# A change to a kernel

A Trainium2 kernel in raw Bass. Each change is traced through the code before it is run; then its result is given, and at the end why.

## The inputs

From the reference program:

~~~python
kernel_name = 'mk_decoder_preln_d1_seqx_r8_b0f0e4'
~~~

The reference program's inputs, by name, type and shape:

~~~text
x: float32 [64, 64, 128]
ctx_1024: float32 [64, 64, 128]
L0_attn_Wv: float32 [128, 128]
L0_attn_bv: float32 [128]
L0_attn_Wo: float32 [128, 128]
L0_attn_bo: float32 [128]
L0_ffn_router_w: float32 [7, 128]
L0_ffn_routing_bias: float32 [7]
L0_ffn_sw1: float32 [352, 128]
L0_ffn_sw2: float32 [128, 352]
L0_ffn_sw3: float32 [352, 128]
L0_ffn_ew1: float32 [7, 352, 128]
L0_ffn_ew2: float32 [7, 128, 352]
L0_ffn_ew3: float32 [7, 352, 128]
~~~

## The kernel

This version passes the check below. Parts that the changes do not touch are left out, as marked.

~~~python
from contextlib import ExitStack
import concourse.bass as bass
from concourse import mybir
P = 128
D = 128
S = 64
B = 64
H = 16
DK = D // H
NB = P // S
U = B // NB
G = 2
HG = H // G
HP = H // 2
E = 7
NE = E + 1
I = 352
NTOK = B * S
CH = 3
LAST = I - (CH - 1) * P
SLOTS = (NTOK + E * (P - 1)) // P
NROW = 4
ROW = 2 * D + 2
WT, TOK = 2 * D, 2 * D + 1
RING = 8
CHUNK = 4
VW = 2 * 2 * DK
K_DIRECT = RING // CHUNK
NOWHERE = 1.0e6
EPS = 1e-5
KNEE = 8.0
Q_KNEE = 1.0 + 2.718281828459045 ** -KNEE
F32 = mybir.dt.float32
I32 = mybir.dt.int32
ALU = mybir.AluOpType
ACT = mybir.ActivationFunctionType
AX = mybir.AxisListType
def build(nc, x, ctxk, ctxv, wv, bv, wo, bo, rw, rb, wup, wdn, ident, hmask, tri, small, tokens, out):
    ctx = ExitStack()
    with ctx:
        def sb(name, shape, dt=F32):
            return ctx.enter_context(nc.sbuf_tensor(name, shape, dt))
        sems = {}
        def sem(name):
            if name not in sems:
                sems[name] = ctx.enter_context(nc.semaphore(name))
            return sems[name]
        ring = sb("ring", [P, RING * (NB * HG * S + 2 * 2 * P)])
        kx = ring[:, 0:RING * NB * HG * S].rearrange("p (u b h k) -> p u b h k", u=RING, b=NB, h=HG)
        vx = ring[:, RING * NB * HG * S:].rearrange("p (u c) -> p u c", u=RING)
        hs_all = ring[:, 0:SLOTS * ROW].rearrange("p (s c) -> p s c", s=SLOTS)
        x_all = sb("x_all", [P, U, D])
        h_all = sb("h_all", [P, U, D])
        hT_all = sb("hT_all", [P, U, D])
        wup_sb = sb("wup_sb", [P, NE, 2 * I])
        wdn_sb = sb("wdn_sb", [P, NE, CH, D])
        wv_sb = sb("wv_sb", [P, D])
        wo_sb = sb("wo_sb", [P, D])
        rw_sb = sb("rw_sb", [P, E])
# ... lines 60 to 75 left out
        nowhere_row = sb("nowhere_row", [P, ROW])
# ... lines 77 to 83 left out
        NORM = {"s": 0, "p": 1, "x": 2}
# ... lines 85 to 98 left out
        bank = [ctx.enter_context(nc.psum_tensor(f"bank{i}", [P, 512], F32)) for i in range(8)]
        ps_s = {"s": [bank[0], bank[1]], "x": [bank[2], bank[3]]}
        ps_o = {"s": bank[4], "x": bank[5]}
        ps_wT = {k: ps_o[k][:, 0:G * P].rearrange("p (g q) -> p g q", g=G) for k in "sx"}
        ps_w = {k: ps_o[k][:, G * P:] for k in "sx"}
        ps_xT = ps_pT = ps_hT = bank[6][:, 0:P]
        ps_v = bank[6][:, P:2 * P]
        ps_qT = ps_oT = ps_wo = ps_bias = bank[7][:, 0:P]
        ps_r = bank[6][:, 512 - U * E:].rearrange("p (u e) -> p u e", e=E)
        rowb = [sb(f"rowb{i}", [P, ROW]) for i in range(NROW)]
        place = [sb(f"place{i}", [P, 1], I32) for i in range(NROW)]
        token = [sb(f"token{i}", [P, 1], I32) for i in range(NROW)]
        yrow = [sb(f"yrow{i}", [P, D]) for i in range(NROW)]
        fx = [sb(f"fx{i}", [P, D]) for i in range(2)]
        fhT = [sb(f"fhT{i}", [P, D]) for i in range(2)]
        wtile = [sb(f"wtile{i}", [P, 2 * I]) for i in range(2)]
        gT = [sb(f"gT{i}", [P, CH, P]) for i in range(2)]
        ps_gate = [bank[0], bank[1]]
        ps_up = [bank[2], bank[3]]
        ps_y = [bank[6][:, 0:D], bank[7][:, 0:D]]
        ps_fhT = [bank[4][:, 0:P], bank[5][:, 0:P]]
        rt = {n: sb(f"rt_{n}", [P, U, E]) for n in ("l", "cl", "q", "pr", "t", "ml", "key", "eq", "oh")}
        r1 = {n: sb(f"r1_{n}", [P, U]) for n in ("max", "win", "q", "p", "tw", "rtw", "c1", "pos")}
        meta = sb("meta", [P, U, 2])
        et = {n: sb(f"et_{n}", [P, E, U]) for n in ("pad", "incl", "pos", "cmp")}
        e1 = {n: sb(f"e1_{n}", [P, E]) for n in ("n", "tiles", "ctiles")}
        se_cmp = sb("se_cmp", [P, SLOTS, E])
        se_f = sb("se_f", [P, SLOTS])
        slot_expert = sb("slot_expert", [P, SLOTS], I32)
        ps_pre, ps_tot = bank[4][:, 0:E * U], bank[4][:, E * U:2 * E * U]
        load = lambda eng, dst, src, name: eng.dma_start(dst, src).then_inc(sem(name), 16)
        def at(unit):
            return unit + 1
        def steps(eng, body, n, head, tail, turn=2):
            for t in range(head):
                body(t, t % turn)
            with eng.Fori(0, (n - head - tail) // turn) as i:
                for k in range(turn):
                    body(i * turn + (head + k), (head + k) % turn)
            for t in range(n - tail, n):
                body(t, t % turn)
        DELAY = {"n": 0, "p": 1, "s": 2, "o": 3, "x": 4, "y": 5, "r": 6}
        px_turn = lambda t: t + 1
        def phase_a(body):
            for t in range(U + 6):
                u = {k: t - d for k, d in DELAY.items()}
                body(t, u, lambda k: 0 <= u[k] < U)
        def wait_apart(eng, *waits):
            waits = [(name, value if isinstance(value, int) else eng.snap(eng.to_reg(value))) for name, value in waits]
            eng.wait_ge(sem("ready"), 1)
            for name, value in waits:
                eng.wait_ge(sem(name), value)
        def expert_of(s, engine):
            return nc.values_load_multi_w_load_instructions(
                slot_expert[0:1, s:s + 1] if isinstance(s, int) else slot_expert[0:1, bass.ds(s, 1)],
                engines=[engine], min_val=0, max_val=E - 1,
                skip_runtime_bounds_check_because="a count of 0/1 comparisons, clamped to E - 1 by DVE")[1][0]
        def early_unit(u):
            return isinstance(u, int) and u < 2
        def first_unit(u):
            return isinstance(u, int) and u < 1
        block = ctx.enter_context(nc.Block())
        o_dram = nc.dram_tensor("attention_out", (U, NB, H, S, DK), F32, kind="Internal").ap()
        o_rows = o_dram.rearrange("u b h q d -> (u b h q d)").rearrange("(u p c) -> u p c", p=P, c=D)
        hs_dram = nc.dram_tensor("sorted_rows", (SLOTS * P, ROW), F32, kind="Internal").ap()
        hs_tiles = hs_dram.rearrange("(s p) c -> p s c", p=P)
        kpack = nc.dram_tensor("cross_keys", (S, U, NB, D), F32, kind="Internal").ap()
        xv = x.rearrange("(u p) d -> p u d", p=P)
        @block.sync
        def _(sp):
            load(sp, x_all[:, 0:2, :], xv[:, 0:2, :], "l_x0")
            load(sp, id_sb[:], ident, "l_first")
            load(sp, wv_sb[:], wv, "l_first")
# ... lines 172 to 192 left out
            def cross_values(u):
                if u >= RING:
                    sp.wait_ge(sem("x_pv"), G * (u - RING + 1))
                for h2 in range(2):
                    rows = slice(S * h2, S * (h2 + 1))
                    load(sp, vx[rows, u % RING, :].rearrange("p (a e) -> p a e", e=VW)[:, :, DK * h2:DK * (h2 + 1)],
                         ctxv[rows, u, :].rearrange("p (a d) -> p a d", d=DK), f"l_vx{u % RING}")
            def keys_of_step(t, heads):
                c, q = t // CHUNK, t % CHUNK
                if c < 2 and q == 0:
                    sp.wait_ge(sem(f"kx_zero{c}"), 1)
                if c >= 2 and q == 0:
                    sp.wait_ge(sem("x_sc"), CHUNK * (c - 1))
                    sp.wait_ge(sem(f"k_packed{c // 2}"), 16 * NB)
                cross_keys(c, heads)
            def body(t, u, live):
# ... lines 209 to 229 left out
                    load(sp, tok_sb[:], tokens, "l_router")
                    load(sp, tri_sb[:], tri, "l_router")
                if t % CHUNK == CHUNK - 1 or t == U + 4:
                    rows = min(CHUNK, SLOTS - t // CHUNK * CHUNK)
                    load(sp, hs_tiles[:, t // CHUNK * CHUNK:t // CHUNK * CHUNK + rows, :],
                         nowhere_row[:, :].unsqueeze(1).broadcast_to([P, rows, ROW]), "prefilled")
            sp.wait_ge(sem("nowhere"), 1)
            phase_a(body)
            for n in range(NROW):
                sp.wait_ge(sem(f"b_sent{n}"), 16 * (U // NROW))
            load(sp, hs_all[:, 0, :], hs_tiles[:, 0, :], "c_row0")
            load(sp, hs_all[:, 1, :], hs_tiles[:, 1, :], "c_row1")
            with sp.Fori(0, (SLOTS - 2) // 2) as i:
                for k in range(2):
                    sp.wait_ge(sem(f"c_row{k}"), i * 16 + 16)
                    load(sp, hs_all[:, i * 2 + (2 + k), :], hs_tiles[:, i * 2 + (2 + k), :], f"c_row{k}")
        N_FIRST, N_SECOND, N_ROUTER = 16 * 4, 16 * 4, 16 * 4
        V_UNIT = 16 * 2
        def keys_landed(c):
            return sum(16 * H * (1 if d >= K_DIRECT else NB) for d in range(c % 2, c + 1, 2))
        @block.gpsimd
        def _(pool):
            nc.gpsimd.memset(mhalf[:], -0.5).then_inc(sem("ready"), 1)
            for i in range(2):
                nc.gpsimd.memset(mv[i][:], 1.0).then_inc(sem("mv_set"), 1)
            nc.gpsimd.memset(nowhere_row[:, 0:TOK], 0.0)
            nc.gpsimd.memset(nowhere_row[:, TOK:ROW], NOWHERE).then_inc(sem("nowhere"), 1)
            nc.gpsimd.memset(et["pad"][:], 0.0).then_inc(sem("pad_zero"), 1)
            sums_of = lambda v, h2: v[S * h2:S * (h2 + 1), :].rearrange("p (a s e) -> p a s e", s=2, e=2 * DK)[
                :, :, 1, DK * h2:DK * (h2 + 1)]
            for i in range(2):
                nc.gpsimd.memset(v_s[i][:], 0.0).then_inc(sem("v_zero"), 1)
            pool.wait_ge(sem("v_zero"), 2)
            for i in range(2):
                for h2 in range(2):
                    nc.gpsimd.memset(sums_of(v_s[i], h2), 1.0).then_inc(sem("v_ones"), 1)
            pool.wait_ge(sem("v_ones"), 4)
            pool.wait_ge(sem("ready"), 1)
            def normed(k, t, u, dst, free):
                i = t % 2
                if free is not None and u >= 1:
                    pool.wait_ge(sem(free), u)
                nc.gpsimd.tensor_scalar(dst, x_all[:, u, :], nmean[i][:, NORM[k]:NORM[k] + 1], rs[i][:, NORM[k]:NORM[k] + 1],
                                        ALU.add, ALU.mult).then_inc(sem(f"{k}_xn"), 1)
            def body(t, u, live):
                i = t % 2
                pool.wait_ge(sem("mv_set"), 2)
                if live("o"):
                    if u["o"] == 0:
                        pool.wait_ge(sem("obias"), 1)
                    pool.wait_ge(sem("p_xn"), at(u["o"]))
                    nc.gpsimd.tensor_tensor(x_all[:, u["o"], :], x_all[:, u["o"], :], obias[:], ALU.add).then_inc(sem("p_xb"), 1)
                if live("x"):
                    pool.wait_ge(sem("s_mv"), at(u["x"]))
# ... lines 284 to 287 left out
                if live("n") or live("r"):
                    if live("n"):
                        pool.wait_ge(sem("p_mv"), at(u["n"]))
                    if live("r"):
                        pool.wait_ge(sem("x_mv"), at(u["r"]))
                    nc.gpsimd.tensor_scalar(ve[:, 1:3], mv[i][:, 1:3, 1], EPS, None, ALU.add).then_inc(sem("px_ve"), 1)
                    if u["n"] >= 2:
                        pool.wait_ge(sem("p_xn"), min(u["n"] - 1, U))
                    if u["r"] >= 2:
                        pool.wait_ge(sem("x_xn"), u["r"] - 1)
                    nc.gpsimd.tensor_scalar(nmean[i][:, 1:3], mv[i][:, 1:3, 0], -1.0, None, ALU.mult).then_inc(sem("px_mean"), 1)
                    pool.wait_ge(sem("px_ve"), px_turn(t))
                    nc.gpsimd.tensor_tensor(rs[i][:, 1:3], ve[:, 1:3], mhalf[:], ALU.pow).then_inc(sem("px_rs"), 1)
                if live("x"):
                    pool.wait_ge(sem("s_mv"), at(u["x"]))
                    nc.gpsimd.tensor_scalar(ve[:, 0:1], mv[i][:, 0, 1:2], EPS, float(DK), ALU.add, ALU.mult).then_inc(sem("s_ve"), 1)
                if live("n") or live("r"):
                    pool.wait_ge(sem("px_rs"), px_turn(t))
# ... lines 306 to 308 left out
                if live("x"):
                    if u["x"] >= 2:
                        pool.wait_ge(sem("x_exp"), G * (u["x"] - 1))
                    pool.wait_ge(sem("s_ve"), at(u["x"]))
                    nc.gpsimd.tensor_tensor(rs[i][:, 0:1], ve[:, 0:1], mhalf[:, 0:1], ALU.pow).then_inc(sem("s_rs"), 1)
                if live("r"):
                    normed("x", t, u["r"], h_all[:, u["r"], :], None)
                if live("p"):
# ... lines 317 to 319 left out
                    nc.gpsimd.tensor_tensor(
                        k_s[:], pT[:].rearrange("p (b k) -> p b k", b=NB).unsqueeze(2).broadcast_to([P, NB, HG, S]),
                        hmask_sb[:, 0:HG].unsqueeze(1).unsqueeze(3).broadcast_to([P, NB, HG, S]), ALU.mult).then_inc(sem("s_khd"), 1)
                if live("y"):
                    pool.wait_ge(sem("x_on"), at(u["y"]))
                    nc.gpsimd.tensor_tensor(x_all[:, u["y"], :], x_all[:, u["y"], :],
                                            on["x"][:].rearrange("p a c d -> p (a c d)"), ALU.add).then_inc(sem("x_x"), 1)
                if t == 1:
                    nc.gpsimd.memset(vx[:, :, :], 0.0).then_inc(sem("vx_zero"), 1)
                    pool.wait_ge(sem("vx_zero"), 1)
                    for h2 in range(2):
                        nc.gpsimd.memset(sums_of(vx[:, :, :].rearrange("p u c -> p (u c)"), h2), 1.0).then_inc(sem("vx_ready"), 1)
                    pool.wait_ge(sem("vx_ready"), 2)
                if t == 2:
                    nc.gpsimd.memset(kx[:, CHUNK:RING, :, :, :], 0.0).then_inc(sem("kx_zero1"), 1)
                    nc.gpsimd.memset(wdn_sb[0:P - LAST, :, CH - 1, :], 0.0).then_inc(sem("overlap_zero"), 1)
                    pool.wait_ge(sem("overlap_zero"), 1)
            phase_a(body)
            pool.wait_ge(sem("prefilled"), 16 * ((SLOTS + CHUNK - 1) // CHUNK))
            def send(n, p):
                wait_apart(pool, ("f_y", at(n)))
                pool.indirect_dma_start(
                    out=hs_dram, out_offset=bass.IndirectOffsetOnAxis(ap=place[p][:, 0:1], axis=0),
                    in_=rowb[p][:, :], in_offset=None).then_inc(sem(f"b_sent{p}"), 16)
            steps(pool, send, U, 0, 0, turn=NROW)
            def put(s, p):
                wait_apart(pool, ("f_y", at(s + U)))
                pool.indirect_dma_start(
                    out=out, out_offset=bass.IndirectOffsetOnAxis(ap=token[p][:, 0:1], axis=0),
                    in_=yrow[p][:, :], in_offset=None,
                    bounds_check=NTOK - 1, oob_is_err=False).then_inc(sem(f"c_put{p}"), 16)
            steps(pool, put, SLOTS, 0, SLOTS % NROW, turn=NROW)
            for q in range(NROW):
                pool.wait_ge(sem(f"c_put{q}"), 16 * len(range(q, SLOTS, NROW)))
        @block.tensor
        def _(pe):
            pe.wait_ge(sem("l_first"), N_FIRST)
            pe.wait_ge(sem("v_ones"), 4)
            def scores(k, u, q, keys):
                if u >= 1:
                    pe.wait_ge(sem(f"{k}_prT"), G * u)
                for g, b in ((0, 0), (1, 1), (0, 1), (1, 0)):
                    last = nc.tensor.matmul(ps_s[k][g][S * b:S * (b + 1), :], q[S * g:S * (g + 1), S * b:S * (b + 1)],
                                            keys[S * g:S * (g + 1), b, :, :].rearrange("p h k -> p (h k)"),
                                            start=True, stop=True)
                last.then_inc(sem(f"{k}_sc"), 1)
            def turn(k, u, g):
                pe.wait_ge(sem(f"{k}_exp"), G * u + g + 1)
                for i in range(4):
                    last = nc.tensor.transpose(ps_s[k][g][:, i * P:(i + 1) * P],
                                               pr[k][:, g, 2 * i:2 * i + 2, :].rearrange("p h k -> p (h k)"), id_sb[:])
                last.then_inc(sem(f"{k}_turn"), 1)
            def weigh(k, u, g, values):
                pe.wait_ge(sem(f"{k}_prT"), G * u + g + 1)
                if g == 0 and u >= 1:
                    pe.wait_ge(sem(f"{k}_on"), u)
                for b in range(NB):
                    for i in range(4):
                        pair = NB * (4 * g + i) + b
                        last = nc.tensor.matmul(ps_wT[k][VW * i:VW * (i + 1), g, S * b:S * (b + 1)],
                                                values[:, VW * pair:VW * (pair + 1)],
                                                prT[k][:, g, i, S * b:S * (b + 1)], start=True, stop=True,
                                                tile_position=(0, VW * i))
                last.then_inc(sem(f"{k}_pv"), 1)
            def turn_back(k, u):
                pe.wait_ge(sem(f"{k}_oe"), at(u))
                for g in range(G):
                    last = nc.tensor.transpose(ps_w[k][:, P * g:P * (g + 1)], oT[k][:, g, :], id_sb[:])
                last.then_inc(sem(f"{k}_ot"), 1)
            def body(t, u, live):
# ... lines 390 to 430 left out
                if live("r"):
                    pe.wait_ge(sem("x_xn"), at(u["r"]))
                    pe.wait_ge(sem("p_v"), min(u["r"] + 6, U))
                    pe.wait_ge(sem("p_pT"), min(u["r"] + 6, U))
                    nc.tensor.transpose(ps_hT, h_all[:, u["r"], :], id_sb[:]).then_inc(sem("r_hT"), 1)
                if live("y"):
                    turn_back("x", u["y"])
# ... lines 438 to 464 left out
            def up(n, p, weights, tokens):
                for ps, first, done in ((ps_gate, 0, "f_gate"), (ps_up, I, "f_up")):
                    for c in range(CH):
                        start = first + min(c * P, I - P)
                        last = nc.tensor.matmul(ps[p][:, c * P:(c + 1) * P], weights[:, start:start + P], tokens,
                                                start=True, stop=True)
                    last.then_inc(sem(done), 1)
            def down(n, p, expert):
                pe.wait_ge(sem("f_g"), at(n))
                if not early_unit(n):
                    pe.wait_ge(sem("f_y"), at(n) - 2)
                for c in range(CH):
                    last = nc.tensor.matmul(ps_y[p], gT[p][:, c, :], wdn_sb[:, expert, c, :], start=(c == 0), stop=(c == CH - 1))
                last.then_inc(sem("f_down"), 1)
            def shared_up(n, p):
                up(n, p, wup_sb[:, E, :], hT_all[:, n, :])
            def shared(n, p):
                down(n, p, E)
                if not (isinstance(n, int) and n + 2 >= U):
                    shared_up(n + 2, p)
            shared_up(0, 0)
            shared_up(1, 1)
            pe.wait_ge(sem("l_router"), N_ROUTER)
            pe.wait_ge(sem("chosen"), 1)
            by_et = rt["oh"][:].rearrange("p u e -> p e u")
            nc.tensor.matmul(ps_pre, tri_sb[:, 0, :], by_et, start=True, stop=True)
            nc.tensor.matmul(ps_tot, tri_sb[:, 1, :], by_et, start=True, stop=True).then_inc(sem("counted"), 1)
            steps(pe, shared, U, 4, 2)
            def to_hT(s, p):
                pe.wait_ge(sem("c_fx"), at(s))
                if not early_unit(s):
                    pe.wait_ge(sem("f_hT"), at(s) - 2)
                nc.tensor.transpose(ps_fhT[p], fx[p][:], id_sb[:]).then_inc(sem("c_hT"), 1)
            def routed_up(s, p):
                pe.wait_ge(sem("c_w"), at(s))
                pe.wait_ge(sem("f_hT"), at(s))
                up(s + U, p, wtile[p][:], fhT[p][:])
            def routed(s, p):
                tail = isinstance(s, int)
                down(s + U, p, expert_of(s, mybir.EngineType.PE))
                if not (tail and s + 3 >= SLOTS):
                    to_hT(s + 3, 1 - p)
                if not (tail and s + 2 >= SLOTS):
                    routed_up(s + 2, p)
            pe.wait_ge(sem("experts"), 1)
            to_hT(0, 0)
            to_hT(1, 1)
            routed_up(0, 0)
            to_hT(2, 0)
            routed_up(1, 1)
            steps(pe, routed, SLOTS, 2, 4)
        @block.scalar
        def _(act):
            act.wait_ge(sem("ready"), 1)
            nc.scalar.activation(warm[:], mhalf[:, 0:1], ACT.Exp)
            act.wait_ge(sem("v_ones"), 4)
            def exp(k, t, u, g):
                act.wait_ge(sem(f"{k}_sub"), G * u + g + 1)
                if k == "x":
                    act.wait_ge(sem("s_rs"), at(u))
                nc.scalar.activation(pr[k][:, g, :, :], pr[k][:, g, :, :], ACT.Exp,
                                     scale=rs[t % 2][:, 0:1] if k == "x" else float(DK) ** -0.5).then_inc(sem(f"{k}_exp"), 1)
            def turned(k, u, g):
                act.wait_ge(sem(f"{k}_turn"), G * u + g + 1)
                if u >= 1:
                    act.wait_ge(sem(f"{k}_pv"), G * (u - 1) + g + 1)
                nc.scalar.copy(prT[k][:, g, :, :].rearrange("p i q -> p (i q)"), ps_s[k][g][:, :]).then_inc(sem(f"{k}_prT"), 1)
            def evicted(k, u):
                act.wait_ge(sem(f"{k}_pv"), G * at(u))
                if u >= 1:
                    act.wait_ge(sem(f"{k}_ot"), u)
                nc.scalar.copy(oT[k][:], ps_wT[k]).then_inc(sem(f"{k}_oe"), 1)
# ... lines 537 to 602 left out
            phase_a(body)
            def silu(n, p):
                act.wait_ge(sem("f_gate"), at(n))
                if not early_unit(n):
                    act.wait_ge(sem("f_down"), at(n) - 2)
                nc.scalar.activation(gT[p][:].rearrange("p c q -> p (c q)"), ps_gate[p][:, 0:CH * P],
                                     ACT.Silu).then_inc(sem("f_act"), 1)
            act.wait_ge(sem("clipped"), 1)
            nc.scalar.activation(rt["q"][:], rt["cl"][:], ACT.Exp, scale=-1.0).then_inc(sem("exped"), 1)
            steps(act, silu, U, 2, 0)
            def tile_weights(s, p):
                act.wait_ge(sem("f_up"), at(s + U) - 2)
                nc.scalar.copy(wtile[p][:], wup_sb[:, expert_of(s, mybir.EngineType.Activation), :]).then_inc(sem("c_w"), 1)
            def routed_hT(s, p):
                act.wait_ge(sem("c_hT"), at(s))
                act.wait_ge(sem("f_up"), at(s + U) - 2)
                nc.scalar.copy(fhT[p][:], ps_fhT[p]).then_inc(sem("f_hT"), 1)
            def routed(s, p):
                if not (isinstance(s, int) and s + 1 >= SLOTS):
                    silu(s + (U + 1), 1 - p)
                if not (isinstance(s, int) and s + 3 >= SLOTS):
                    routed_hT(s + 3, 1 - p)
                    tile_weights(s + 3, 1 - p)
            act.wait_ge(sem("experts"), 1)
            tile_weights(0, 0)
            tile_weights(1, 1)
            routed_hT(0, 0)
            routed_hT(1, 1)
            silu(U, 0)
            routed_hT(2, 0)
            tile_weights(2, 0)
            steps(act, routed, SLOTS, 3, 3)
        @block.vector
        def _(dve):
            done = [0]
            def link(ins):
                done[0] += 1
                ins.then_inc(sem("chain"), 1)
                dve.wait_ge(sem("chain"), done[0])
            nc.vector.memset(kx[:, 0:CHUNK, :, :, :], 0.0).then_inc(sem("kx_zero0"), 1)
            def moments(k, u):
                if u >= 1:
                    dve.wait_ge(sem(f"{k}_mv"), u)
                nc.vector.bn_stats(st[k][:], x_all[:, u, :]).then_inc(sem(f"{k}_st"), 1)
            def mean_variance(k, t, u):
                dve.wait_ge(sem(f"{k}_st"), at(u))
                dve.wait_ge(sem("mv_set"), 2)
                if k == "s" and u >= 2:
                    dve.wait_ge(sem("s_ve"), u - 1)
                    dve.wait_ge(sem("s_xn"), u - 1)
                if k != "s" and t >= 2:
                    dve.wait_ge(sem("px_ve"), px_turn(t - 2))
                    dve.wait_ge(sem("px_mean"), px_turn(t - 2))
                nc.vector.bn_aggr(mv[t % 2][:, NORM[k], :], st[k][:]).then_inc(sem(f"{k}_mv"), 1)
            def scores_of(k, g):
                return ps_s[k][g][:, :].rearrange("p (h k) -> p h k", h=HG)
            def maximum(k, u, g):
                if g == 0:
                    dve.wait_ge(sem(f"{k}_sc"), at(u))
                nc.vector.tensor_reduce(mx[k][:, g, :], scores_of(k, g), AX.X, ALU.max).then_inc(sem(f"{k}_mx"), 1)
            def soften(k, u, g):
                dve.wait_ge(sem(f"{k}_mx"), G * u + g + 1)
                if u >= 1:
                    dve.wait_ge(sem(f"{k}_turn"), G * (u - 1) + g + 1)
                nc.vector.tensor_tensor(pr[k][:, g, :, :], scores_of(k, g), mx[k][:, g, :].unsqueeze(2).broadcast_to([P, HG, S]),
                                        ALU.subtract).then_inc(sem(f"{k}_sub"), 1)
            weighed = lambda k: ps_w[k].rearrange("p (a s c d) -> p a s c d", a=HP, s=2, c=2)
            def invert(k, u):
                dve.wait_ge(sem(f"{k}_ot"), at(u))
                nc.vector.reciprocal(rden[k][:], weighed(k)[:, :, 1, :, 0]).then_inc(sem(f"{k}_rden"), 1)
            def normalise(k, u):
                dve.wait_ge(sem(f"{k}_rden"), at(u))
                if k == "s" and u >= 1:
                    dve.wait_ge(sem("s_out"), 16 * NB * u)
                if k == "x" and u >= 1:
                    dve.wait_ge(sem("x_x"), u)
                nc.vector.tensor_tensor(on[k][:], weighed(k)[:, :, 0, :, :], rden[k][:].unsqueeze(3).broadcast_to([P, HP, 2, DK]),
                                        ALU.mult).then_inc(sem(f"{k}_on"), 1)
            X_LOADS = {0: "l_x0", 2: "l_x1", 8: "l_x8", 16: "l_x16", 24: "l_x24"}
            def body(t, u, live):
# ... lines 683 to 685 left out
                if live("x"):
                    dve.wait_ge(sem("p_xb"), at(u["x"]))
                    dve.wait_ge(sem("s_wo"), at(u["x"]))
                    nc.vector.tensor_tensor(x_all[:, u["x"], :], ps_wo, x_all[:, u["x"], :], ALU.add).then_inc(sem("s_x"), 1)
                if live("r"):
                    dve.wait_ge(sem("x_x"), at(u["r"]))
# ... lines 692 to 719 left out
                if t == 1:
# ... lines 721 to 729 left out
                    dve.wait_ge(sem("bias"), 1)
                    nc.vector.tensor_tensor(obias[:], ps_bias, bo_sb[:], ALU.add).then_inc(sem("obias"), 1)
            phase_a(body)
            def gated(n, p):
                dve.wait_ge(sem("f_act"), at(n))
                dve.wait_ge(sem("f_up"), at(n))
                g = gT[p][:].rearrange("p c q -> p (c q)")
                nc.vector.tensor_tensor(g, g, ps_up[p][:, 0:CH * P], ALU.mult).then_inc(sem("f_g"), 1)
            def shared_row(n, p, q, sent):
                if sent is not None:
                    dve.wait_ge(sem(f"b_sent{q}"), sent)
                nc.vector.tensor_copy(rowb[q][:, 0:D], h_all[:, n, :])
                nc.vector.tensor_copy(rowb[q][:, WT:ROW], meta[:, n, :])
                nc.vector.tensor_copy(place[q][:], r1["pos"][:, n:n + 1] if isinstance(n, int) else r1["pos"][:, bass.ds(n, 1)])
                dve.wait_ge(sem("f_down"), at(n))
                nc.vector.scalar_tensor_tensor(
                    rowb[q][:, D:2 * D], ps_y[p], r1["c1"][:, n:n + 1] if isinstance(n, int) else r1["c1"][:, bass.ds(n, 1)],
                    x_all[:, n, :], ALU.mult, ALU.add).then_inc(sem("f_y"), 1)
                dve.wait_ge(sem("f_y"), at(n))
            def b_step(n, k, sent):
                if not (isinstance(n, int) and n + 1 >= U):
                    gated(n + 1, (k + 1) % 2)
                if not first_unit(n):
                    shared_row(n - 1, (k - 1) % 2, (k - 1) % NROW, sent)
            bce = lambda a: a.unsqueeze(2).broadcast_to([P, U, E])
            bcu = lambda a: a.unsqueeze(1).broadcast_to([P, U, E])
            dve.wait_ge(sem("r_r"), U)
            dve.wait_ge(sem("l_router"), N_ROUTER)
            link(nc.vector.tensor_tensor(rt["l"][:], ps_r, bcu(rb_sb[:, :]), ALU.add))
            nc.vector.tensor_scalar(rt["cl"][:], rt["l"][:], -50.0, 50.0, ALU.max, ALU.min).then_inc(sem("clipped"), 1)
# ... lines 760 to 765 left out
            link(nc.vector.tensor_tensor(rt["eq"][:], rt["key"][:], bce(r1["max"][:, :]), ALU.is_ge))
            link(nc.vector.tensor_tensor(rt["t"][:], rt["eq"][:], bcu(first_wins), ALU.mult))
            link(nc.vector.tensor_reduce(r1["win"][:], rt["t"][:], AX.X, ALU.max))
            nc.vector.tensor_tensor(rt["oh"][:], rt["t"][:], bce(r1["win"][:, :]), ALU.is_equal).then_inc(sem("chosen"), 1)
            dve.wait_ge(sem("chosen"), 1)
            gated(0, 0)
            b_step(0, 0, None)
            weights = [
                lambda: nc.vector.tensor_tensor(rt["pr"][:], rt["q"][:], rt["oh"][:], ALU.mult),
                lambda: nc.vector.tensor_reduce(r1["q"][:], rt["pr"][:], AX.X, ALU.add),
                lambda: nc.vector.reciprocal(r1["p"][:], r1["q"][:]),
                lambda: nc.vector.tensor_scalar(r1["p"][:], r1["p"][:], 1e-8, 1.0 - 1e-8, ALU.max, ALU.min),
                lambda: nc.vector.tensor_scalar(r1["tw"][:], r1["p"][:], 0.5, 1e-8, ALU.add, ALU.add),
                lambda: nc.vector.tensor_scalar(r1["tw"][:], r1["tw"][:], 0.5, 2.0, ALU.max, ALU.min),
                lambda: nc.vector.reciprocal(r1["rtw"][:], r1["tw"][:]),
                lambda: nc.vector.tensor_scalar(r1["c1"][:], r1["rtw"][:], 0.5, None, ALU.mult),
# ... lines 782 to 792 left out
                lambda: nc.vector.tensor_tensor(flat(et["pos"][:]), flat(et["incl"][:]), ps_pre, ALU.add),
                lambda: nc.vector.tensor_tensor(et["pos"][:], et["pos"][:], rt["oh"][:].rearrange("p u e -> p e u"), ALU.mult),
                lambda: nc.vector.tensor_reduce(r1["pos"][:], et["pos"][:].rearrange("p e u -> p u e"), AX.X, ALU.add)]
# ... lines 796 to 798 left out
            for k in range(max(len(weights), len(places))):
                for name, run in (("weight_steps", weights), ("place_steps", places)):
                    if k < len(run):
                        if k > 0:
                            dve.wait_ge(sem(name), k)
                        run[k]().then_inc(sem(name), 1)
            dve.wait_ge(sem("weight_steps"), len(weights))
            dve.wait_ge(sem("place_steps"), len(places))
            dve.wait_ge(sem("x_xn"), U)
            PEEL = 6
            for n in range(1, PEEL):
                b_step(n, n, 16 * ((n - 1) // NROW) if n > NROW else None)
            link(nc.vector.tensor_tensor_scan(e1["ctiles"][:], e1["tiles"][:], et["pad"][:, 0, 0:E], 0.0, ALU.add, ALU.add))
            link(nc.vector.tensor_tensor(se_cmp[:], slot_no.unsqueeze(2).broadcast_to([P, SLOTS, E]),
                                         e1["ctiles"][:, :].unsqueeze(1).broadcast_to([P, SLOTS, E]), ALU.is_ge))
            link(nc.vector.tensor_reduce(se_f[:], se_cmp[:], AX.X, ALU.add))
            nc.vector.tensor_scalar(slot_expert[:], se_f[:], float(E - 1), None, ALU.min).then_inc(sem("experts"), 1)
            with dve.Fori(0, (U - PEEL - 2) // NROW) as i:
                for k in range(NROW):
                    b_step(i * NROW + (PEEL + k), PEEL + k, i * 16 + 16 * ((PEEL + k - 1) // NROW))
            for n in range(U - 2, U):
                b_step(n, n, 16 * ((n - 1) // NROW))
            shared_row(U - 1, (U - 1) % 2, (U - 1) % NROW, 16 * ((U - 1) // NROW))
            def routed_in(s, p, landed):
                dve.wait_ge(sem(f"c_row{p}"), landed)
                if not early_unit(s):
                    dve.wait_ge(sem("c_hT"), at(s) - 2)
                nc.vector.tensor_copy(fx[p][:], hs_all[:, s, 0:D]).then_inc(sem("c_fx"), 1)
            def routed_row(s, p, q, put):
                if put is not None:
                    dve.wait_ge(sem(f"c_put{q}"), put)
                nc.vector.tensor_copy(token[q][:], hs_all[:, s, TOK:ROW])
                dve.wait_ge(sem("f_down"), at(s + U))
                nc.vector.scalar_tensor_tensor(yrow[q][:], ps_y[p], hs_all[:, s, WT:WT + 1], hs_all[:, s, D:2 * D],
                                               ALU.mult, ALU.add).then_inc(sem("f_y"), 1)
                dve.wait_ge(sem("f_y"), at(s + U))
            def c_step(s, k, landed, put):
                if not (isinstance(s, int) and s + 1 >= SLOTS):
                    gated(s + (U + 1), (k + 1) % 2)
                if landed is not None:
                    routed_in(s + 4, k % 2, landed)
                if not first_unit(s):
                    routed_row(s - 1, (k - 1) % 2, (k - 1) % NROW, put)
            for s in range(3):
                routed_in(s, s % 2, 16 * (s // 2 + 1))
            gated(U, 0)
            routed_in(3, 1, 32)
            for s in range(PEEL):
                c_step(s, s, 16 * ((s + 4) // 2 + 1), 16 * ((s - 1) // NROW) if s > NROW else None)
            with dve.Fori(0, (SLOTS - 4 - PEEL) // NROW) as i:
                for k in range(NROW):
                    c_step(i * NROW + (PEEL + k), PEEL + k, i * (8 * NROW) + 16 * ((PEEL + k + 4) // 2 + 1),
                           i * 16 + 16 * ((PEEL + k - 1) // NROW))
            for s in range(SLOTS - 4, SLOTS):
                c_step(s, s, None, 16 * ((s - 1) // NROW))
            routed_row(SLOTS - 1, (SLOTS - 1) % 2, (SLOTS - 1) % NROW, 16 * ((SLOTS - 1) // NROW))
def kernel(**inputs):
    import numpy as np
    import concourse.bacc as bacc
# ... lines 858 to 880 left out
    aps = [nc.dram_tensor(k, v.shape, mybir.dt.from_np(v.dtype), kind="ExternalInput").ap() for k, v in arrays.items()]
    out = nc.dram_tensor("out", (NTOK, D), F32, kind="ExternalOutput").ap()
# ... lines 883 to 886 left out
~~~

## The check

Each version is built for the chip and then run in the instruction-level simulator with its race detector on. The run must end, and the outputs must be finite and agree with the reference within bounds. A version can fail by a data race, a semaphore race, a deadlock, NaN or inf, wrong values, a read of memory that it has not written, or a refusal by the build. The simulator fills memory that was never written with NaN and refuses most reads of bytes that still belong to an earlier tile.

## Change 1, to the kernel above

~~~diff
--- before.py
+++ after.py
@@ -20,8 +20,12 @@
 LAST = I - (CH - 1) * P
 SLOTS = (NTOK + E * (P - 1)) // P
 NROW = 4
-ROW = 2 * D + 2
-WT, TOK = 2 * D, 2 * D + 1
+HALF = D + 2
+ROW = 2 * HALF
+WT, TOK = D, D + 1
+LATE = 24
+SPLIT = 8
+PATCHED = 4
 RING = 8
 CHUNK = 4
 VW = 2 * 2 * DK
@@ -49,8 +53,10 @@
         kx = ring[:, 0:RING * NB * HG * S].rearrange("p (u b h k) -> p u b h k", u=RING, b=NB, h=HG)
         vx = ring[:, RING * NB * HG * S:].rearrange("p (u c) -> p u c", u=RING)
         hs_all = ring[:, 0:SLOTS * ROW].rearrange("p (s c) -> p s c", s=SLOTS)
-        x_all = sb("x_all", [P, U, D])
-        h_all = sb("h_all", [P, U, D])
+        rows_all = sb("rows_all", [P, U, ROW])
+        h_all = rows_all[:, :, 0:D]
+        meta = rows_all[:, :, WT:HALF]
+        x_all = rows_all[:, :, HALF:HALF + D]
         hT_all = sb("hT_all", [P, U, D])
         wup_sb = sb("wup_sb", [P, NE, 2 * I])
         wdn_sb = sb("wdn_sb", [P, NE, CH, D])
@@ -105,8 +111,9 @@
         ps_v = bank[6][:, P:2 * P]
         ps_qT = ps_oT = ps_wo = ps_bias = bank[7][:, 0:P]
         ps_r = bank[6][:, 512 - U * E:].rearrange("p (u e) -> p u e", e=E)
-        rowb = [sb(f"rowb{i}", [P, ROW]) for i in range(NROW)]
-        place = [sb(f"place{i}", [P, 1], I32) for i in range(NROW)]
+        place = sb("place", [P, U], I32)
+        place_h = sb("place_h", [P, U - LATE], I32)
+        place_x = sb("place_x", [P, U - LATE], I32)
         token = [sb(f"token{i}", [P, 1], I32) for i in range(NROW)]
         yrow = [sb(f"yrow{i}", [P, D]) for i in range(NROW)]
         fx = [sb(f"fx{i}", [P, D]) for i in range(2)]
@@ -119,7 +126,6 @@
         ps_fhT = [bank[4][:, 0:P], bank[5][:, 0:P]]
         rt = {n: sb(f"rt_{n}", [P, U, E]) for n in ("l", "cl", "q", "pr", "t", "ml", "key", "eq", "oh")}
         r1 = {n: sb(f"r1_{n}", [P, U]) for n in ("max", "win", "q", "p", "tw", "rtw", "c1", "pos")}
-        meta = sb("meta", [P, U, 2])
         et = {n: sb(f"et_{n}", [P, E, U]) for n in ("pad", "incl", "pos", "cmp")}
         e1 = {n: sb(f"e1_{n}", [P, E]) for n in ("n", "tiles", "ctiles")}
         se_cmp = sb("se_cmp", [P, SLOTS, E])
@@ -161,6 +167,7 @@
         o_dram = nc.dram_tensor("attention_out", (U, NB, H, S, DK), F32, kind="Internal").ap()
         o_rows = o_dram.rearrange("u b h q d -> (u b h q d)").rearrange("(u p c) -> u p c", p=P, c=D)
         hs_dram = nc.dram_tensor("sorted_rows", (SLOTS * P, ROW), F32, kind="Internal").ap()
+        hs_halves = hs_dram.rearrange("r (k c) -> (r k) c", k=2)
         hs_tiles = hs_dram.rearrange("(s p) c -> p s c", p=P)
         kpack = nc.dram_tensor("cross_keys", (S, U, NB, D), F32, kind="Internal").ap()
         xv = x.rearrange("(u p) d -> p u d", p=P)
@@ -233,18 +240,27 @@
                     rows = min(CHUNK, SLOTS - t // CHUNK * CHUNK)
                     load(sp, hs_tiles[:, t // CHUNK * CHUNK:t // CHUNK * CHUNK + rows, :],
                          nowhere_row[:, :].unsqueeze(1).broadcast_to([P, rows, ROW]), "prefilled")
-            sp.wait_ge(sem("nowhere"), 1)
+            sp.wait_ge(sem("nowhere"), 3)
             phase_a(body)
-            for n in range(NROW):
-                sp.wait_ge(sem(f"b_sent{n}"), 16 * (U // NROW))
-            load(sp, hs_all[:, 0, :], hs_tiles[:, 0, :], "c_row0")
-            load(sp, hs_all[:, 1, :], hs_tiles[:, 1, :], "c_row1")
-            with sp.Fori(0, (SLOTS - 2) // 2) as i:
+            sp.wait_ge(sem("b_sent"), 16 * LATE)
+            sp.wait_ge(sem("h_sent"), 16 * (U - LATE))
+            for s in range(SPLIT):
+                if s >= 2:
+                    sp.wait_ge(sem(f"c_row{s % 2}"), 16 * (s // 2))
+                load(sp, hs_all[:, s, 0:HALF], hs_tiles[:, s, 0:HALF], f"c_row{s % 2}")
+            sp.wait_ge(sem("x_sent"), 16 * (U - LATE))
+            for s in range(SPLIT):
+                load(sp, hs_all[:, s, HALF:ROW], hs_tiles[:, s, HALF:ROW], f"c_x{s}")
+            for k in range(2):
+                sp.wait_ge(sem(f"c_row{k}"), 8 * SPLIT)
+                load(sp, hs_all[:, SPLIT + k, :], hs_tiles[:, SPLIT + k, :], f"c_row{k}")
+            with sp.Fori(0, (SLOTS - SPLIT - 2) // 2) as i:
                 for k in range(2):
-                    sp.wait_ge(sem(f"c_row{k}"), i * 16 + 16)
-                    load(sp, hs_all[:, i * 2 + (2 + k), :], hs_tiles[:, i * 2 + (2 + k), :], f"c_row{k}")
+                    sp.wait_ge(sem(f"c_row{k}"), i * 16 + 16 * (SPLIT // 2 + 1))
+                    load(sp, hs_all[:, i * 2 + (SPLIT + 2 + k), :], hs_tiles[:, i * 2 + (SPLIT + 2 + k), :], f"c_row{k}")
         N_FIRST, N_SECOND, N_ROUTER = 16 * 4, 16 * 4, 16 * 4
         V_UNIT = 16 * 2
+        N_WEIGHT = 9
         def keys_landed(c):
             return sum(16 * H * (1 if d >= K_DIRECT else NB) for d in range(c % 2, c + 1, 2))
         @block.gpsimd
@@ -252,9 +268,12 @@
             nc.gpsimd.memset(mhalf[:], -0.5).then_inc(sem("ready"), 1)
             for i in range(2):
                 nc.gpsimd.memset(mv[i][:], 1.0).then_inc(sem("mv_set"), 1)
-            nc.gpsimd.memset(nowhere_row[:, 0:TOK], 0.0)
-            nc.gpsimd.memset(nowhere_row[:, TOK:ROW], NOWHERE).then_inc(sem("nowhere"), 1)
+            nc.gpsimd.memset(nowhere_row[:, 0:TOK], 0.0).then_inc(sem("nowhere"), 1)
+            nc.gpsimd.memset(nowhere_row[:, HALF:ROW], 0.0).then_inc(sem("nowhere"), 1)
+            nc.gpsimd.memset(nowhere_row[:, TOK:HALF], NOWHERE).then_inc(sem("nowhere"), 1)
             nc.gpsimd.memset(et["pad"][:], 0.0).then_inc(sem("pad_zero"), 1)
+            nc.gpsimd.memset(rows_all[:, :, HALF + D:ROW], 0.0).then_inc(sem("row_ends"), 1)
+            pool.wait_ge(sem("row_ends"), 1)
             sums_of = lambda v, h2: v[S * h2:S * (h2 + 1), :].rearrange("p (a s e) -> p a s e", s=2, e=2 * DK)[
                 :, :, 1, DK * h2:DK * (h2 + 1)]
             for i in range(2):
@@ -336,19 +355,40 @@
                     pool.wait_ge(sem("overlap_zero"), 1)
             phase_a(body)
             pool.wait_ge(sem("prefilled"), 16 * ((SLOTS + CHUNK - 1) // CHUNK))
-            def send(n, p):
-                wait_apart(pool, ("f_y", at(n)))
+            pool.wait_ge(sem("x_xn"), U)
+            pool.wait_ge(sem("weight_steps"), N_WEIGHT)
+            pool.wait_ge(sem("placed"), 3)
+            def scatter(table, where, n, rows, name):
                 pool.indirect_dma_start(
-                    out=hs_dram, out_offset=bass.IndirectOffsetOnAxis(ap=place[p][:, 0:1], axis=0),
-                    in_=rowb[p][:, :], in_offset=None).then_inc(sem(f"b_sent{p}"), 16)
-            steps(pool, send, U, 0, 0, turn=NROW)
-            def put(s, p):
-                wait_apart(pool, ("f_y", at(s + U)))
+                    out=table, out_offset=bass.IndirectOffsetOnAxis(ap=where[:, n:n + 1], axis=0),
+                    in_=rows, in_offset=None).then_inc(sem(name), 16)
+            for n in range(U):
+                if n < LATE and n % 3 == 0:
+                    scatter(hs_halves, place_h, n // 3, rows_all[:, LATE + n // 3, 0:HALF], "h_sent")
+                pool.wait_ge(sem("f_y"), at(n))
+                if n < LATE:
+                    scatter(hs_dram, place, n, rows_all[:, n, :], "b_sent")
+                else:
+                    scatter(hs_halves, place_x, n - LATE, rows_all[:, n, HALF:ROW], "x_sent")
+            def put_rows(p):
                 pool.indirect_dma_start(
                     out=out, out_offset=bass.IndirectOffsetOnAxis(ap=token[p][:, 0:1], axis=0),
                     in_=yrow[p][:, :], in_offset=None,
                     bounds_check=NTOK - 1, oob_is_err=False).then_inc(sem(f"c_put{p}"), 16)
-            steps(pool, put, SLOTS, 0, SLOTS % NROW, turn=NROW)
+            def put(s, p):
+                wait_apart(pool, ("f_y", at(s + U)))
+                put_rows(p)
+            for s in range(PATCHED):
+                pool.wait_ge(sem("f_y"), at(s + U))
+                pool.wait_ge(sem(f"c_x{s}"), 16)
+                nc.gpsimd.tensor_tensor(yrow[s][:], yrow[s][:], hs_all[:, s, HALF:HALF + D], ALU.add).then_inc(sem("patched"), 1)
+                pool.wait_ge(sem("patched"), s + 1)
+                put_rows(s)
+            with pool.Fori(0, (SLOTS - PATCHED) // NROW) as i:
+                for k in range(NROW):
+                    put(i * NROW + (PATCHED + k), (PATCHED + k) % NROW)
+            for s in range(SLOTS - (SLOTS - PATCHED) % NROW, SLOTS):
+                put(s, s % NROW)
             for q in range(NROW):
                 pool.wait_ge(sem(f"c_put{q}"), 16 * len(range(q, SLOTS, NROW)))
         @block.tensor
@@ -480,8 +520,7 @@
                 up(n, p, wup_sb[:, E, :], hT_all[:, n, :])
             def shared(n, p):
                 down(n, p, E)
-                if not (isinstance(n, int) and n + 2 >= U):
-                    shared_up(n + 2, p)
+                shared_up(n + 2, p)
             shared_up(0, 0)
             shared_up(1, 1)
             pe.wait_ge(sem("l_router"), N_ROUTER)
@@ -489,7 +528,7 @@
             by_et = rt["oh"][:].rearrange("p u e -> p e u")
             nc.tensor.matmul(ps_pre, tri_sb[:, 0, :], by_et, start=True, stop=True)
             nc.tensor.matmul(ps_tot, tri_sb[:, 1, :], by_et, start=True, stop=True).then_inc(sem("counted"), 1)
-            steps(pe, shared, U, 4, 2)
+            steps(pe, shared, U - 2, 4, 0)
             def to_hT(s, p):
                 pe.wait_ge(sem("c_fx"), at(s))
                 if not early_unit(s):
@@ -508,8 +547,10 @@
                     routed_up(s + 2, p)
             pe.wait_ge(sem("experts"), 1)
             to_hT(0, 0)
+            down(U - 2, 0, E)
             to_hT(1, 1)
             routed_up(0, 0)
+            down(U - 1, 1, E)
             to_hT(2, 0)
             routed_up(1, 1)
             steps(pe, routed, SLOTS, 2, 4)
@@ -609,13 +650,15 @@
                                      ACT.Silu).then_inc(sem("f_act"), 1)
             act.wait_ge(sem("clipped"), 1)
             nc.scalar.activation(rt["q"][:], rt["cl"][:], ACT.Exp, scale=-1.0).then_inc(sem("exped"), 1)
-            steps(act, silu, U, 2, 0)
+            steps(act, silu, U - 2, 2, 0)
             def tile_weights(s, p):
-                act.wait_ge(sem("f_up"), at(s + U) - 2)
+                if not early_unit(s):
+                    act.wait_ge(sem("f_up"), at(s + U) - 2)
                 nc.scalar.copy(wtile[p][:], wup_sb[:, expert_of(s, mybir.EngineType.Activation), :]).then_inc(sem("c_w"), 1)
             def routed_hT(s, p):
                 act.wait_ge(sem("c_hT"), at(s))
-                act.wait_ge(sem("f_up"), at(s + U) - 2)
+                if not early_unit(s):
+                    act.wait_ge(sem("f_up"), at(s + U) - 2)
                 nc.scalar.copy(fhT[p][:], ps_fhT[p]).then_inc(sem("f_hT"), 1)
             def routed(s, p):
                 if not (isinstance(s, int) and s + 1 >= SLOTS):
@@ -625,8 +668,10 @@
                     tile_weights(s + 3, 1 - p)
             act.wait_ge(sem("experts"), 1)
             tile_weights(0, 0)
+            silu(U - 2, 0)
+            routed_hT(0, 0)
             tile_weights(1, 1)
-            routed_hT(0, 0)
+            silu(U - 1, 1)
             routed_hT(1, 1)
             silu(U, 0)
             routed_hT(2, 0)
@@ -735,22 +780,15 @@
                 dve.wait_ge(sem("f_up"), at(n))
                 g = gT[p][:].rearrange("p c q -> p (c q)")
                 nc.vector.tensor_tensor(g, g, ps_up[p][:, 0:CH * P], ALU.mult).then_inc(sem("f_g"), 1)
-            def shared_row(n, p, q, sent):
-                if sent is not None:
-                    dve.wait_ge(sem(f"b_sent{q}"), sent)
-                nc.vector.tensor_copy(rowb[q][:, 0:D], h_all[:, n, :])
-                nc.vector.tensor_copy(rowb[q][:, WT:ROW], meta[:, n, :])
-                nc.vector.tensor_copy(place[q][:], r1["pos"][:, n:n + 1] if isinstance(n, int) else r1["pos"][:, bass.ds(n, 1)])
+            def shared_row(n, p):
                 dve.wait_ge(sem("f_down"), at(n))
                 nc.vector.scalar_tensor_tensor(
-                    rowb[q][:, D:2 * D], ps_y[p], r1["c1"][:, n:n + 1] if isinstance(n, int) else r1["c1"][:, bass.ds(n, 1)],
+                    x_all[:, n, :], ps_y[p], r1["c1"][:, n:n + 1] if isinstance(n, int) else r1["c1"][:, bass.ds(n, 1)],
                     x_all[:, n, :], ALU.mult, ALU.add).then_inc(sem("f_y"), 1)
-                dve.wait_ge(sem("f_y"), at(n))
-            def b_step(n, k, sent):
-                if not (isinstance(n, int) and n + 1 >= U):
-                    gated(n + 1, (k + 1) % 2)
+            def b_step(n, k):
+                gated(n + 1, (k + 1) % 2)
                 if not first_unit(n):
-                    shared_row(n - 1, (k - 1) % 2, (k - 1) % NROW, sent)
+                    shared_row(n - 1, (k - 1) % 2)
             bce = lambda a: a.unsqueeze(2).broadcast_to([P, U, E])
             bcu = lambda a: a.unsqueeze(1).broadcast_to([P, U, E])
             dve.wait_ge(sem("r_r"), U)
@@ -769,7 +807,7 @@
             nc.vector.tensor_tensor(rt["oh"][:], rt["t"][:], bce(r1["win"][:, :]), ALU.is_equal).then_inc(sem("chosen"), 1)
             dve.wait_ge(sem("chosen"), 1)
             gated(0, 0)
-            b_step(0, 0, None)
+            b_step(0, 0)
             weights = [
                 lambda: nc.vector.tensor_tensor(rt["pr"][:], rt["q"][:], rt["oh"][:], ALU.mult),
                 lambda: nc.vector.tensor_reduce(r1["q"][:], rt["pr"][:], AX.X, ALU.add),
@@ -804,21 +842,20 @@
                         run[k]().then_inc(sem(name), 1)
             dve.wait_ge(sem("weight_steps"), len(weights))
             dve.wait_ge(sem("place_steps"), len(places))
-            dve.wait_ge(sem("x_xn"), U)
+            nc.vector.tensor_copy(place[:], r1["pos"][:]).then_inc(sem("placed"), 1)
+            nc.vector.tensor_scalar(place_h[:], r1["pos"][:, LATE:U], 2.0, None, ALU.mult).then_inc(sem("placed"), 1)
+            nc.vector.tensor_scalar(place_x[:], r1["pos"][:, LATE:U], 2.0, 1.0, ALU.mult, ALU.add).then_inc(sem("placed"), 1)
             PEEL = 6
             for n in range(1, PEEL):
-                b_step(n, n, 16 * ((n - 1) // NROW) if n > NROW else None)
+                b_step(n, n)
             link(nc.vector.tensor_tensor_scan(e1["ctiles"][:], e1["tiles"][:], et["pad"][:, 0, 0:E], 0.0, ALU.add, ALU.add))
             link(nc.vector.tensor_tensor(se_cmp[:], slot_no.unsqueeze(2).broadcast_to([P, SLOTS, E]),
                                          e1["ctiles"][:, :].unsqueeze(1).broadcast_to([P, SLOTS, E]), ALU.is_ge))
             link(nc.vector.tensor_reduce(se_f[:], se_cmp[:], AX.X, ALU.add))
             nc.vector.tensor_scalar(slot_expert[:], se_f[:], float(E - 1), None, ALU.min).then_inc(sem("experts"), 1)
-            with dve.Fori(0, (U - PEEL - 2) // NROW) as i:
-                for k in range(NROW):
-                    b_step(i * NROW + (PEEL + k), PEEL + k, i * 16 + 16 * ((PEEL + k - 1) // NROW))
-            for n in range(U - 2, U):
-                b_step(n, n, 16 * ((n - 1) // NROW))
-            shared_row(U - 1, (U - 1) % 2, (U - 1) % NROW, 16 * ((U - 1) // NROW))
+            with dve.Fori(0, (U - PEEL - 2) // 2) as i:
+                for k in range(2):
+                    b_step(i * 2 + (PEEL + k), PEEL + k)
             def routed_in(s, p, landed):
                 dve.wait_ge(sem(f"c_row{p}"), landed)
                 if not early_unit(s):
@@ -827,10 +864,15 @@
             def routed_row(s, p, q, put):
                 if put is not None:
                     dve.wait_ge(sem(f"c_put{q}"), put)
-                nc.vector.tensor_copy(token[q][:], hs_all[:, s, TOK:ROW])
+                nc.vector.tensor_copy(token[q][:], hs_all[:, s, TOK:HALF])
                 dve.wait_ge(sem("f_down"), at(s + U))
-                nc.vector.scalar_tensor_tensor(yrow[q][:], ps_y[p], hs_all[:, s, WT:WT + 1], hs_all[:, s, D:2 * D],
-                                               ALU.mult, ALU.add).then_inc(sem("f_y"), 1)
+                if isinstance(s, int) and s < PATCHED:
+                    nc.vector.tensor_scalar(yrow[q][:], ps_y[p], hs_all[:, s, WT:TOK], None, ALU.mult).then_inc(sem("f_y"), 1)
+                else:
+                    if isinstance(s, int) and s < SPLIT:
+                        dve.wait_ge(sem(f"c_x{s}"), 16)
+                    nc.vector.scalar_tensor_tensor(yrow[q][:], ps_y[p], hs_all[:, s, WT:TOK], hs_all[:, s, HALF:HALF + D],
+                                                   ALU.mult, ALU.add).then_inc(sem("f_y"), 1)
                 dve.wait_ge(sem("f_y"), at(s + U))
             def c_step(s, k, landed, put):
                 if not (isinstance(s, int) and s + 1 >= SLOTS):
@@ -839,16 +881,21 @@
                     routed_in(s + 4, k % 2, landed)
                 if not first_unit(s):
                     routed_row(s - 1, (k - 1) % 2, (k - 1) % NROW, put)
-            for s in range(3):
-                routed_in(s, s % 2, 16 * (s // 2 + 1))
+            routed_in(0, 0, 16)
+            b_step(U - 2, U - 2)
+            routed_in(1, 1, 16)
+            routed_in(2, 0, 32)
+            shared_row(U - 2, 0)
+            shared_row(U - 1, 1)
             gated(U, 0)
             routed_in(3, 1, 32)
-            for s in range(PEEL):
+            CPEEL = 10
+            for s in range(CPEEL):
                 c_step(s, s, 16 * ((s + 4) // 2 + 1), 16 * ((s - 1) // NROW) if s > NROW else None)
-            with dve.Fori(0, (SLOTS - 4 - PEEL) // NROW) as i:
+            with dve.Fori(0, (SLOTS - 4 - CPEEL) // NROW) as i:
                 for k in range(NROW):
-                    c_step(i * NROW + (PEEL + k), PEEL + k, i * (8 * NROW) + 16 * ((PEEL + k + 4) // 2 + 1),
-                           i * 16 + 16 * ((PEEL + k - 1) // NROW))
+                    c_step(i * NROW + (CPEEL + k), CPEEL + k, i * (8 * NROW) + 16 * ((CPEEL + k + 4) // 2 + 1),
+                           i * 16 + 16 * ((CPEEL + k - 1) // NROW))
             for s in range(SLOTS - 4, SLOTS):
                 c_step(s, s, None, 16 * ((s - 1) // NROW))
             routed_row(SLOTS - 1, (SLOTS - 1) % 2, (SLOTS - 1) % NROW, 16 * ((SLOTS - 1) // NROW))
~~~

### Trace

**Step 1. The hunks in order.**
- Constants: HALF=130, ROW=260, WT=128, TOK=129, LATE=24, SPLIT=8, PATCHED=4.
- `rows_all` replaces `x_all`, `h_all` and `meta`, which become views of it.
- `rowb` goes. `place` becomes [P,32], with `place_h` and `place_x` at [P,8].
- `hs_halves` views `sorted_rows` as half rows.
- SP: waits `nowhere` 3, `b_sent`, `h_sent`, `x_sent`; loads on `c_row*` and `c_x0..7`.
- Pool: split memsets, `row_ends`, unrolled scatters, patched puts.
- PE: `shared` runs 30 units; `down(30)` and `down(31)` move between the routed starts.
- ACT: `silu(30)` and `silu(31)` move; early `f_up` waits go.
- DVE: in-place `shared_row`, `placed`, waits on `f_y` and `x_xn` go, CPEEL=10.

**Step 2. Sizes.** U=32 and SLOTS=4985//128=38. `hs_all` needs 38·260=9880 of the ring's 12288 floats. `rows_all` has 8320 floats against 8192+64 before, while four `rowb` of 258 go. SBUF use shrinks.

**Step 3. Are all columns of `rows_all` written before a scatter reads them?** Columns 0..127 are `h_all`, written by Pool's `normed("x")`. Columns 130..257 are `x_all`. Columns 258 and 259 come from `memset(rows_all[:, :, HALF + D:ROW], 0.0)`. Columns 128 and 129 are `meta`, whose writer is in left-out lines. Pool waits `x_xn` 32, `weight_steps` 9 and `placed` 3. Eight weight lambdas are printed, and more may lie in the omitted block, so 9 cannot be checked here. `placed` follows DVE's wait for `len(weights)`, so a larger list is covered too.

**Step 4. The filler row.** Columns 0..128 are 0, 129 is NOWHERE and 130..259 are 0. Three increments come and SP waits for 3. An unused slot row therefore has a token out of bounds and weight 0, as before.

**Step 5. Index arithmetic.** Full row r of `hs_dram` is half rows 2r and 2r+1 of width 130. `place_h` = 2·pos and `place_x` = 2·pos+1, at most 9727, which is exact in fp32. Both read `r1["pos"]` after `place_steps`. Column n//3 pairs with unit 24+n//3 for n=0,3,..,21: eight scatters, so `h_sent` ends at 128. `b_sent` ends at 384 for units 0..23. `x_sent` ends at 128 for 24..31.

**Step 6. Shared completion semaphores.** Many scatters in flight share `b_sent`. The Trainium skill's page on DMA warns that a partial count is unsafe when DMAs share a semaphore. SP waits for the complete totals 384, 128 and 128, and each has no later increment, so no partial count is trusted.

**Step 7. Does SP's early read of h halves meet the x scatters?** SP reads columns 0..129 after `b_sent` and `h_sent`. The scatters still possible then use odd half rows, columns 130..259 of a row. The bytes are disjoint. The x halves are read only after `x_sent` 128. A detector that counts a scatter as touching the whole table would object, but the earlier scatters were also unordered among themselves. This is the main residual doubt.

**Step 8. In-place write of `x_all`.** DVE dropped `x_xn` ≥ 32. Could it overwrite what Pool's `normed` still reads? `dve.wait_ge(sem("r_r"), U)` remains, and `shared_row` waits `f_down`. PE reached that after its `r` transposes, each behind `x_xn` at(u). The reads are finished. Pool reads unit n only after `f_y` ≥ n+1, and no later write touches it.

**Step 9. SP loads.** On `c_row0`, slots 0,2,4,6 each wait for the prior one, reaching 64; `c_row1` does the same. Then `8 * SPLIT`=64 is awaited, and slots 8 and 9 bring 80. The loop has 14 trips: the first waits 80 and loads 10 and 11, the last loads 36 and 37. DVE asks 16·(s//2+1): slot 4 gives 48, slot 8 gives 80, slot 14 gives 128. All match.

**Step 10. Hand-over on the four engines.** DVE's loop runs 12 trips, n=6..29, ending with `gated(30)` and `shared_row(28)`.
- `gated(30)` needs `f_act` 31. ACT, after `experts` and `tile_weights(0)`, runs `silu(30)`, needing `f_gate` 31 and `f_down` 29. PE's `shared` covers 0..29, so both arrive.
- DVE `routed_in(0)` lets PE do `to_hT(0)`. `down(30)` needs `f_g` 31 and `f_y` 29: both present.
- ACT `routed_hT(0)`, `tile_weights(1)`, then `silu(31)` needs `f_down` 30, given by `down(29)`.
- DVE `gated(31)`, `shared_row(29)`, `routed_in(1)`, then `routed_in(2)` needs `c_hT` 1.
- PE `to_hT(1)`, `routed_up(0)` with `c_w` 1 and `f_hT` 1, then `down(31)` needs `f_g` 32 and `f_y` 30.
- DVE `shared_row(30)` and `(31)` need `f_down` 31 and 32. `gated(32)` needs `silu(32)`, behind `f_down` 31.

No cycle exists here. `routed_in(0)` also needs `f_y` 24 through Pool and SP, long since reached.

**Step 11. Banks and buffers in that window.** `routed_up(0)` overwrites banks 0 and 2 after `f_g` 31, hence after `silu(30)` and `gated(30)` read them. `routed_up(1)` overwrites 1 and 3 after `f_g` 32. `down(30)` writes bank 6 after row 28 was read; `down(31)` writes bank 7 after row 29. `to_hT(0)` writes bank 4, whose `ps_pre` and `ps_tot` DVE read before `c_fx` 1. `wtile` and `fhT` have no earlier reader for slots 0 and 1, so the removed `f_up` waits guarded nothing. `routed_hT(2)` still needs `f_up` 33.

**Step 12. Patched rows.** For s=0..3 DVE writes `yrow[s]` = y·w. Pool waits `f_y` s+33 and `c_x{s}`, adds the x half in SBUF (legal for Pool), waits `patched` s+1, then sends. DVE reuses `yrow[0]` for slot 4 only after `c_put0` 16. Slots 4..7 wait `c_x` on DVE; slots 8 and 9 came as whole rows. `CPEEL`=10 keeps the integer cases in the peel. The loop has 6 trips, s=10..33, then 34..37.

**Step 13. Pool puts.** Eight trips cover 4..35, then 36 and 37 use buffers 0 and 1. Totals are 160,160,144,144, matching the final waits.

**Step 14. Forecast.** No printed line gives a fault. The riskiest access is SP's load of h halves while x halves may still be scattered into the same table; `place_x` = 2·pos+1 with the `x_sent` wait closes it by bytes. The unseen ninth weight step and the detector's view of scatters leave some doubt. The forecast is a pass.

Verdict before the run: it passes the check (chance of passing: 77 in 100).

### Result

The version passed the check. It also gave the right result on a Trainium2 chip.

## Why change 1 passed

A near version read memory that it had not written, or went out of bounds:

~~~text
RuntimeError: Attempt to read data for sbuf tensor rows_all (id: 7) accessed memory that's partially uninitialized
~~~

From that version to this one:

~~~diff
--- before.py
+++ after.py
@@ -273,4 +273,6 @@
             nc.gpsimd.memset(nowhere_row[:, TOK:HALF], NOWHERE).then_inc(sem("nowhere"), 1)
             nc.gpsimd.memset(et["pad"][:], 0.0).then_inc(sem("pad_zero"), 1)
+            nc.gpsimd.memset(rows_all[:, :, HALF + D:ROW], 0.0).then_inc(sem("row_ends"), 1)
+            pool.wait_ge(sem("row_ends"), 1)
             sums_of = lambda v, h2: v[S * h2:S * (h2 + 1), :].rearrange("p (a s e) -> p a s e", s=2, e=2 * DK)[
                 :, :, 1, DK * h2:DK * (h2 + 1)]
~~~

The new row is 260 floats, but only 258 carry data. `h_all` fills columns 0..127, `meta` is the view of 128..129, and `x_all` fills 130..257. Columns 258..259 belong to no view, yet two scatters read them: `rows_all[:, n, :]` for units 0..23, and `rows_all[:, n, HALF:ROW]` for units 24..31.

The line that keeps this right is `nc.gpsimd.memset(rows_all[:, :, HALF + D:ROW], 0.0)`, with `pool.wait_ge(sem("row_ends"), 1)` behind it on the engine that issues the scatters. The near version lacks exactly these two lines, and its run stopped on a read of `rows_all` that was "partially uninitialized". The message names the tensor and not the instruction. The likely reader is the first `b_sent` scatter, since the `h_sent` scatter before it reads only `0:HALF`.

The rule comes from the message and the check: a transfer may not read bytes that nothing wrote. The printed code moves these two columns but never computes with them, since DVE and, for the patched rows, Pool take `HALF:HALF + D`. Their content could therefore not change the output, and the near version on a chip is not run.

The other half of the design holds by index. `place_h` = 2·pos and `place_x` = 2·pos+1 reach disjoint half rows. SP reads x halves only after `x_sent` 128, the full total.

The trace in hindsight. The forecast was right. Step 3 decided it: it split the row by column and named the `row_ends` memset as the writer of 258 and 259, which the near run confirms. Step 14 ranked the early h-half loads above it as the riskiest access. The pass settles that doubt for the checker: it accepts the byte-disjoint halves. It also settles Step 3's open ninth weight step, because Pool's wait for 9 was met. The writer of `meta` and that ninth step rested on left-out lines.

To carry over. When separate buffers are merged into one padded row that is then moved whole, list every column of the new row with its writer, padding included, before the first transfer reads it.
